# A change to a kernel

A Trainium2 kernel in Tile. Each change is traced through the code before it is run; then its result is given, and at the end why.

## The inputs

The reference program's inputs, by name, type and shape:

~~~text
x: float32 [16, 512, 512]
ctx_768: float32 [16, 120, 384]
g_xattn: float32 [1]
g_ffn: float32 [1]
L0_xattn_Wq: float32 [512, 512]
L0_xattn_bq: float32 [512]
L0_xattn_Wk: float32 [384, 512]
L0_xattn_bk: float32 [512]
L0_xattn_Wv: float32 [384, 512]
L0_xattn_bv: float32 [512]
L0_xattn_Wo: float32 [512, 512]
L0_xattn_bo: float32 [512]
L0_ffn_weight_q: int8 [512, 512]
L0_ffn_weight_scale: float32 [512]
L0_ffn_bias: float32 [512]
~~~

## The kernel

This version passes the check below.

~~~python
from contextlib import ExitStack
import concourse.bass as bass
import concourse.tile as tile
from concourse import mybir, bass_isa
from concourse.masks import make_identity
from concourse._compat import with_exitstack
FP = mybir.dt.float32
HP = mybir.dt.float16
I8 = mybir.dt.int8
I32 = mybir.dt.int32
AF = mybir.ActivationFunctionType
ALU = mybir.AluOpType
AX = mybir.AxisListType
PSUM = bass.MemoryType.PSUM
B, S, D, DC, KV = 16, 512, 512, 384, 120
NS = S // 128
NJ = 4
NG = 4
CQ = D // 128
CK = DC // 128
MAGIC = 12582912.0
PERIOD = 44.0
XBUFS = 5
QSBUFS = 4
XQ_SHARED = False
MSH = 2.0 ** -15
EXPMASK = 0x7F800000
@with_exitstack
def flamingo(ctx, tc, x, y, g_x, g_f, Wq, bq, Wk, bk, Wv, bv, Wo, bo, w8, wsc, fb, out):
    nc = tc.nc
    act, dve, pool, pe, sp = nc.scalar, nc.vector, nc.gpsimd, nc.tensor, nc.sync
    cp = ctx.enter_context(tc.tile_pool(name="const", bufs=1))
    xp = ctx.enter_context(tc.tile_pool(name="xp", bufs=XBUFS))
    fp = ctx.enter_context(tc.tile_pool(name="fp", bufs=2))
    ffp = ctx.enter_context(tc.tile_pool(name="ffp", bufs=4))
    hp = ctx.enter_context(tc.tile_pool(name="hp", bufs=1))
    qsp = ctx.enter_context(tc.tile_pool(name="qsp", bufs=QSBUFS))
    pp = ctx.enter_context(tc.tile_pool(name="pp", bufs=4))
    op = ctx.enter_context(tc.tile_pool(name="op", bufs=4))
    sm = ctx.enter_context(tc.tile_pool(name="sm", bufs=3))
    ps_s = ctx.enter_context(tc.tile_pool(name="ps_s", bufs=1, space=PSUM))
    ps_o = ctx.enter_context(tc.tile_pool(name="ps_o", bufs=1, space=PSUM))
    ps_g = ctx.enter_context(tc.tile_pool(name="ps_g", bufs=4, space=PSUM))
    x_v = x.rearrange("b (p s) d -> b p s d", s=NS)
    o_v = out.rearrange("b (p s) d -> b p s d", s=NS)
    xt = {}
    def load_x(b):
        xt[b] = xp.tile([128, NS, D], FP, tag="x", name=f"x{b}")
        sp.dma_start(out=xt[b], in_=x_v[b])
    load_x(0)
    wf_q = [pp.tile([128, 2, D], FP, tag="P", name=f"wfq{i}") for i in range(2)]
    for i in range(2):
        act.dma_start(out=wf_q[i], in_=Wq[256 * i : 256 * i + 256, :].rearrange("(c p) n -> p c n", p=128))
    bias3 = cp.tile([128, 3, NJ], FP)
    for i, v in enumerate((bq, bk, bv)):
        act.dma_start(out=bias3[:, i, :], in_=v.rearrange("(j p) -> p j", p=128))
    gates = cp.tile([128, 2], FP)
    act.dma_start(out=gates[:, 0:1], in_=g_x.partition_broadcast(128))
    act.dma_start(out=gates[:, 1:2], in_=g_f.partition_broadcast(128))
    tg = cp.tile([128, 2], FP)
    act.activation(tg, gates, AF.Tanh)
    mhalf = cp.tile([128, NS], FP)
    pool.memset(mhalf, -0.5)
    magic = cp.tile([128, 1], FP)
    pool.memset(magic, MAGIC)
    ident = cp.tile([128, 128], HP)
    make_identity(nc, ident)
    sel = cp.tile([KV, NG, 32], FP)
    pool.memset(sel, 0.0)
    for g in range(NG):
        pool.memset(sel[:, g].rearrange("p (a b) -> p a b", b=NG)[:, :, g : g + 1], 1.0)
    ks = [cp.tile([97, NG, NJ, KV], HP, name=f"ks{i}") for i in range(2)]
    kd = cp.tile([128, NJ, NG, KV], HP)
    pool.memset(kd, 0.0)
    yhl = cp.tile([128, 2, DC], HP)
    for i in range(2):
        pool.memset(ks[i][96:97], -(2.0 ** 15))
    pool.memset(yhl, 0.0)
    stat = cp.tile([128, 8], FP)
    sall = cp.tile([128, 8], FP)
    part = cp.tile([128, 8], FP)
    def amax(dst, src, ax):
        dve.tensor_reduce(dst, src, ax, ALU.max, apply_absolute_value=True)
    for i in range(2):
        amax(part[:, i : i + 1], wf_q[i], AX.XY)
    dve.tensor_tensor(stat[:, 0:1], part[:, 0:1], part[:, 1:2], ALU.max)
    amax(stat[:, 1:2], bias3[:, 0, :], AX.X)
    pool.partition_all_reduce(sall[:, 0:2], stat[:, 0:2], 128, bass_isa.ReduceOp.max)
    def pow2(dst, src):
        dve.tensor_scalar(dst, src, 1e-12, None, ALU.max)
        dve.tensor_single_scalar(dst.bitcast(I32), dst.bitcast(I32), EXPMASK, ALU.bitwise_and)
    tq = cp.tile([128, 1], FP)
    dve.scalar_tensor_tensor(tq, sall[:, 1:2], 1.0 / 512, sall[:, 0:1], ALU.mult, ALU.add)
    p_q = cp.tile([128, 1], FP)
    pow2(p_q, tq)
    s_q = cp.tile([128, 1], FP)
    dve.reciprocal(s_q, p_q)
    dve.tensor_scalar(s_q, s_q, 8.0, None, ALU.mult)
    bq4 = cp.tile([128, NJ], FP)
    dve.tensor_scalar(bq4, bias3[:, 0, :], s_q, 4.0, ALU.mult, ALU.mult)
    w_q = cp.tile([128, 2, CQ, D], HP)
    w_k = cp.tile([128, 2, CK, D], HP)
    w_v = cp.tile([128, 2, CK, D], HP)
    w_o = cp.tile([128, 2, CQ, D], HP)
    def split(wt, c0, n, src, s):
        act.activation(wt[:, 0, c0 : c0 + n, :], src, AF.Copy, scale=s)
        dve.scalar_tensor_tensor(
            wt[:, 1, c0 : c0 + n, :], src, s, wt[:, 0, c0 : c0 + n, :], ALU.mult, ALU.subtract
        )
    for i in range(2):
        split(w_q, 2 * i, 2, wf_q[i], s_q)
    y_f = y.rearrange("b k d -> (b k d)").rearrange("(p f) -> p f", p=128)
    NYF = B * KV * DC // 128
    yp = cp.tile([128, 6], FP)
    for i in range(6):
        yt = qsp.tile([128, NYF // 6], FP, tag="qs", name=f"ys{i}")
        sp.dma_start(out=yt, in_=y_f[:, i * (NYF // 6) : (i + 1) * (NYF // 6)])
        amax(yp[:, i : i + 1], yt, AX.X)
    amax(stat[:, 7:8], yp, AX.X)
    def load_k(w, nm):
        ts = [pp.tile([128, 2, D], FP, tag="P", name=f"wf{nm}{i}") for i in range(2)]
        act.dma_start(out=ts[0], in_=w[0:256, :].rearrange("(c p) n -> p c n", p=128))
        act.dma_start(out=ts[1][:, 0:1, :], in_=w[256:384, :].rearrange("(c p) n -> p c n", p=128))
        return ts
    wf_k = load_k(Wk, "k")
    wf_v = load_k(Wv, "v")
    for i, ts in ((2, wf_k), (4, wf_v)):
        amax(part[:, i : i + 1], ts[0], AX.XY)
        amax(part[:, i + 1 : i + 2], ts[1][:, 0, :], AX.X)
        dve.tensor_tensor(stat[:, i : i + 1], part[:, i : i + 1], part[:, i + 1 : i + 2], ALU.max)
    amax(stat[:, 3:4], bias3[:, 1, :], AX.X)
    amax(stat[:, 5:6], bias3[:, 2, :], AX.X)
    wf_o = [hp.tile([128, 2, D], FP, tag=t, name=f"wfo{i}") for i, t in enumerate(("oh", "ol"))]
    for j in range(NJ):
        for i in range(2):
            act.dma_start(
                out=wf_o[i][32 * j : 32 * j + 32],
                in_=Wo[128 * j + 64 * i : 128 * j + 64 * i + 64, :].rearrange("(g d) n -> d g n", d=32),
            )
    for i in range(2):
        amax(part[:, i : i + 1], wf_o[i], AX.XY)
    dve.tensor_tensor(stat[:, 6:7], part[:, 0:1], part[:, 1:2], ALU.max)
    pool.partition_all_reduce(sall[:, 2:8], stat[:, 2:8], 128, bass_isa.ReduceOp.max)
    pv = cp.tile([128, 6], FP)
    dve.tensor_scalar(pv[:, 0:1], sall[:, 2:3], 1e-12, None, ALU.max)
    dve.tensor_scalar(pv[:, 1:2], sall[:, 4:5], 1e-12, None, ALU.max)
    dve.tensor_scalar(pv[:, 2:4], sall[:, 6:8], 1e-12, None, ALU.max)
    ay = cp.tile([128, 1], FP)
    dve.tensor_scalar(ay, sall[:, 7:8], float(DC), None, ALU.mult)
    dve.scalar_tensor_tensor(pv[:, 4:5], sall[:, 2:3], ay, sall[:, 3:4], ALU.mult, ALU.add)
    dve.scalar_tensor_tensor(pv[:, 5:6], sall[:, 4:5], ay, sall[:, 5:6], ALU.mult, ALU.add)
    pow2(pv, pv)
    iv = cp.tile([128, 6], FP)
    dve.reciprocal(iv, pv)
    s8 = cp.tile([128, 4], FP)
    dve.tensor_scalar(s8, iv[:, 0:4], 8.0, None, ALU.mult)
    s_y = s8[:, 3:4]
    py64 = cp.tile([128, 1], FP)
    dve.tensor_scalar(py64, pv[:, 3:4], 1.0 / 64, None, ALU.mult)
    s_k = cp.tile([128, 1], FP)
    dve.tensor_scalar(s_k, iv[:, 4:5], 2.0 ** 9, None, ALU.mult)
    c_k = cp.tile([128, 1], FP)
    dve.scalar_tensor_tensor(c_k, pv[:, 0:1], py64, s_k, ALU.mult, ALU.mult)
    c_v = cp.tile([128, 1], FP)
    dve.tensor_tensor(c_v, pv[:, 1:2], py64, ALU.mult)
    bks = cp.tile([128, NJ], FP)
    dve.tensor_scalar(bks, bias3[:, 1, :], s_k, None, ALU.mult)
    s_o = cp.tile([128, 1], FP)
    dve.tensor_scalar(s_o, iv[:, 5:6], 2.0 ** 13, None, ALU.mult)
    c_o = cp.tile([128, 1], FP)
    dve.scalar_tensor_tensor(c_o, pv[:, 5:6], 2.0 ** -16, pv[:, 2:3], ALU.mult, ALU.mult)
    dve.tensor_tensor(c_o, c_o, tg[:, 0:1], ALU.mult)
    e_s = cp.tile([128, 1], FP)
    dve.scalar_tensor_tensor(e_s, pv[:, 4:5], (32.0 ** -0.5) / (32.0 * 512.0), p_q, ALU.mult, ALU.mult)
    split(w_k, 0, 2, wf_k[0], s8[:, 0:1])
    split(w_k, 2, 1, wf_k[1][:, 0:1, :], s8[:, 0:1])
    split(w_v, 0, 2, wf_v[0], s8[:, 1:2])
    split(w_v, 2, 1, wf_v[1][:, 0:1, :], s8[:, 1:2])
    for i in range(2):
        split(w_o, 2 * i, 2, wf_o[i], s8[:, 2:3])
    bvb = cp.tile([KV, D], FP)
    act.dma_start(out=bvb, in_=bv.partition_broadcast(KV))
    bob = cp.tile([128, D], FP)
    act.dma_start(out=bob, in_=bo.partition_broadcast(128))
    wsg = cp.tile([128, D], FP)
    act.dma_start(out=wsg, in_=wsc.partition_broadcast(128))
    fbb = cp.tile([128, D], FP)
    act.dma_start(out=fbb, in_=fb.partition_broadcast(128))
    dve.tensor_scalar(bob, bob, tg[:, 0:1], None, ALU.mult)
    dve.tensor_scalar(wsg, wsg, tg[:, 1:2], None, ALU.mult)
    dve.tensor_scalar(fbb, fbb, tg[:, 1:2], None, ALU.mult)
    w8t = pp.tile([128, CQ * D // 4], I32, tag="P", name="w8t")
    act.dma_start(out=w8t.rearrange("p (c n) -> p c n", c=CQ), in_=w8.rearrange("(c p) n -> p c n", p=128))
    w8h = pp.tile([128, CQ * D], HP, tag="P", name="w8h")
    pool.tensor_copy(w8h, w8t.bitcast(I8))
    w_f = cp.tile([128, CQ * CQ, 128], HP)
    sp.dma_start_transpose(w_f, w8h)
    w_fv = w_f.rearrange("p (o i) n -> p i o n", i=CQ)
    plan = []
    def at(t, f, *args):
        plan.append((t, len(plan), f, args))
    def rstd_of(mv, tagp):
        ve = sm.tile([128, NS], FP, tag=tagp + "ve", name="ve")
        pool.tensor_scalar(ve, mv[:, :, 1], 1e-5, None, ALU.add)
        r0 = sm.tile([128, NS], FP, tag=tagp + "r0", name="r0")
        pool.tensor_tensor(r0, ve, mhalf, ALU.pow)
        t = sm.tile([128, NS], FP, tag=tagp + "t", name="t")
        pool.tensor_tensor(t, r0, r0, ALU.mult)
        pool.tensor_tensor(t, t, ve, ALU.mult)
        pool.tensor_scalar(t, t, -0.5, 1.5, ALU.mult, ALU.add)
        return r0, t
    xT, V, QS, qhl, OT = {}, {}, {}, {}, {}
    def plan_A(b, T):
        box = {}
        def stats(s):
            if s == 0:
                box["st"] = sm.tile([128, NS, 6], FP, tag="st1", name="st1")
                box["mv"] = sm.tile([128, NS, 2], FP, tag="mv1", name="mv1")
            dve.bn_stats(box["st"][:, s, :], xt[b][:, s, :])
            dve.bn_aggr(box["mv"][:, s, :], box["st"][:, s, :])
        def scal1():
            box["rt"] = rstd_of(box["mv"], "a")
        def scal2():
            box["r4"] = sm.tile([128, NS], FP, tag="r4", name="r4")
            dve.scalar_tensor_tensor(box["r4"], box["rt"][0], 4.0, box["rt"][1], ALU.mult, ALU.mult)
        def norm(s):
            box["xf", s] = ffp.tile([128, D], FP, tag="f", name="xf")
            dve.tensor_scalar(
                box["xf", s], xt[b][:, s, :], box["mv"][:, s, 0:1], box["r4"][:, s : s + 1],
                ALU.subtract, ALU.mult,
            )
        def high(s):
            if s == 0:
                box["xh"] = hp.tile([128, NS, D], HP, tag="xh", name="xh")
            act.activation(box["xh"][:, s, :], box["xf", s], AF.Copy)
        def low(s):
            if s == 0:
                box["xl"] = hp.tile([128, NS, D], HP, tag="xl", name="xl")
            pool.tensor_tensor(box["xl"][:, s, :], box["xf", s], box["xh"][:, s, :], ALU.subtract)
        def addb(s):
            pool.tensor_tensor(xt[b][:, s, :], xt[b][:, s, :], bob, ALU.add)
        def tr(i):
            t = hp.tile([128, NS * CQ, 128], HP, tag=f"xT{i}", name=f"xT{i}")
            sp.dma_start_transpose(t, box[("xh", "xl")[i]].rearrange("p s d -> p (s d)"))
            xT[b, i] = t.rearrange("d (s c) p -> d c s p", c=CQ)
        if b:
            at(T - 66, load_x, b)
        for s in range(NS):
            at(T - 60 + s, stats, s)
        at(T - 55.9, scal1)
        at(T - 54.5, scal2)
        for s in range(NS):
            at(T - 54 + 2.5 * s, norm, s)
            at(T - 53.4 + 2.5 * s, high, s)
            at(T - 52.7 + 2.5 * s, low, s)
            at(T - 22 + 3 * s, addb, s)
        at(T - 44.5, tr, 0)
        at(T - 43.5, tr, 1)
    def plan_K(b, T):
        i = b % 2
        box = {}
        def ld():
            box["y"] = hp.tile([KV, DC], FP, tag="y", name="yt")
            sp.dma_start(out=box["y"], in_=y[b])
        def yhigh():
            act.activation(yhl[0:KV, 0, :], box["y"], AF.Copy, scale=s_y[0:KV])
        def ylow():
            dve.scalar_tensor_tensor(
                yhl[0:KV, 1, :], box["y"], s_y[0:KV], yhl[0:KV, 0, :], ALU.mult, ALU.subtract
            )
        def tr():
            box["yT"] = hp.tile([128, 2, CK, 128], HP, tag="yT", name="yT")
            sp.dma_start_transpose(
                box["yT"].rearrange("d h c p -> d (h c) p"), yhl.rearrange("p h d -> p (h d)")
            )
        def kproj():
            yT = box["yT"]
            pk = ps_g.tile([128, NJ, KV], FP, tag="g", name="pk")
            for j in range(NJ):
                n = 0
                for c in range(CK):
                    for (wi, yi) in ((0, 0), (0, 1), (1, 0)):
                        pe.matmul(
                            pk[:, j, :], w_k[:, wi, c, 128 * j : 128 * j + 128], yT[:, yi, c, 0:KV],
                            start=n == 0, stop=n == 3 * CK - 1,
                        )
                        n += 1
            box["pk"] = pk
        def kfull():
            box["kf"] = hp.tile([128, NJ, KV], FP, tag="kf", name="kf")
            dve.scalar_tensor_tensor(
                box["kf"], box["pk"], c_k, bks.unsqueeze(2).to_broadcast([128, NJ, KV]),
                ALU.mult, ALU.add,
            )
        def khigh():
            box["kh"] = hp.tile([128, NJ, KV], HP, tag="kh", name="kh")
            act.activation(box["kh"], box["kf"], AF.Copy)
        def klow():
            box["kl"] = hp.tile([128, NJ, KV], HP, tag="kl", name="kl")
            pool.tensor_tensor(box["kl"], box["kf"], box["kh"], ALU.subtract)
        def dkd(g):
            r = slice(32 * g, 32 * g + 32)
            sp.dma_start(out=kd[r, :, g, :], in_=box["kh"][r])
        def dks(g):
            r = slice(32 * g, 32 * g + 32)
            sp.dma_start(out=ks[i][0:32, g], in_=box["kh"][r])
            sp.dma_start(out=ks[i][32:64, g], in_=box["kh"][r])
            sp.dma_start(out=ks[i][64:96, g], in_=box["kl"][r])
        def vproj():
            yT = box["yT"]
            box["pv"] = pvv = ps_g.tile([KV, D], FP, tag="g", name="pvv")
            n = 0
            for c in range(CK):
                for (yi, wi) in ((0, 0), (0, 1), (1, 0)):
                    pe.matmul(
                        pvv, yT[:, yi, c, 0:KV], w_v[:, wi, c, :], start=n == 0, stop=n == 3 * CK - 1
                    )
                    n += 1
        def vfull():
            V[b] = fp.tile([KV, D], FP, tag="V", name="V")
            dve.scalar_tensor_tensor(V[b], box["pv"], c_v[0:KV], bvb, ALU.mult, ALU.add)
        at(T - 72, ld)
        at(T - 58, yhigh)
        at(T - 57, ylow)
        at(T - 56, tr)
        at(T - 52, kproj)
        at(T - 49.8, kfull)
        at(T - 49, khigh)
        at(T - 48.4, klow)
        for g in range(NG):
            at(T - 48.3 + 0.7 * g, dkd, g)
            at(T - 42 + 2 * g, dks, g)
        at(T - 14, vproj)
        at(T - 11.5, vfull)
    def plan_Q(b, T):
        box = {}
        def proj(j):
            box["p", j] = pq = ps_g.tile([128, S], FP, tag="g", name="pq")
            n = 0
            for c in range(CQ):
                for (wi, xi) in ((0, 0), (0, 1), (1, 0)):
                    pe.matmul(
                        pq.rearrange("p (s t) -> p s t", t=128),
                        w_q[:, wi, c, 128 * j : 128 * j + 128], xT[b, xi][:, c],
                        start=n == 0, stop=n == 3 * CQ - 1,
                    )
                    n += 1
        def high(j):
            if j == 0:
                qhl[b] = fp.tile([128, NJ, S], HP, tag="qh", name="qh")
            act.activation(qhl[b][:, j, :], box["p", j], AF.Identity, bias=bq4[:, j : j + 1])
        def low(j):
            if j == 0:
                box["ql"] = hp.tile([128, NJ, S], HP, tag="xl", name="ql")
            dve.scalar_tensor_tensor(
                box["ql"][:, j, :], box["p", j], bq4[:, j : j + 1], qhl[b][:, j, :],
                ALU.add, ALU.subtract,
            )
        def stack(g):
            t = qsp.tile([97, NJ, S], HP, tag="qs", name=f"qs{b}_{g}")
            QS[b, g] = t
            r = slice(32 * g, 32 * g + 32)
            sp.dma_start(out=t[0:32], in_=qhl[b][r])
            sp.dma_start(out=t[32:64], in_=box["ql"][r])
            sp.dma_start(out=t[64:96], in_=qhl[b][r])
        def mx(j, s):
            box["m", j, s] = pm = ps_g.tile([128, NG, KV], FP, tag="g", name="pm")
            pe.matmul(pm, qhl[b][:, j, 128 * s : 128 * s + 128], kd[:, j], start=True, stop=True)
        def red(j, s):
            if j == 0 and s == 0:
                box["M"] = sm.tile([128, NS, NG, NJ], FP, tag="M", name="M")
            dve.tensor_reduce(box["M"][:, s, :, j], box["m", j, s], AX.X, ALU.max)
        def mh():
            box["Mh"] = sm.tile([128, NS, NG * NJ], HP, tag="Mh", name="Mh")
            dve.tensor_scalar(box["Mh"], box["M"].rearrange("p s g j -> p s (g j)"), MSH, None, ALU.mult)
        def mt():
            box["pmt"] = pmt = ps_g.tile([16, S], FP, tag="g", name="pmt")
            for s in range(NS):
                pe.matmul(pmt[:, 128 * s : 128 * s + 128], box["Mh"][:, s, :], ident, start=True, stop=True)
        def me():
            box["mT"] = hp.tile([16, S], HP, tag="mT", name="mT")
            act.activation(box["mT"], box["pmt"], AF.Copy)
        def row(g):
            sp.dma_start(out=QS[b, g][96:97], in_=box["mT"][4 * g : 4 * g + 4, :])
        for j in range(NJ):
            t = T - 40 + 6.5 * j
            at(t, proj, j)
            at(t + 2.8, high, j)
            at(t + 3.5, low, j)
            for s in range(NS):
                at(t + 4 + 1.4 * s, mx, j, s)
                at(t + 4.4 + 1.4 * s, red, j, s)
        for g in range(NG):
            at(T - 16.3 + 2 * g, stack, g)
            at(T - 8.3 + 0.7 * g, row, g)
        at(T - 11.4, mh)
        at(T - 11.0, mt)
        at(T - 10.5, me)
    def plan_D(b, T):
        i = b % 2
        box = {}
        P = {}
        def sc(g, h):
            box["s", g, h] = pss = ps_s.tile([KV, 2, S], FP, tag="s", name="pss")
            for k in range(2):
                j = 2 * h + k
                pe.matmul(pss[:, k, :], ks[i][:, g, j, :], QS[b, g][:, j, :], start=True, stop=True)
        def ex(g, h):
            P[g, h] = pp.tile([KV, 2, S], FP, tag="P", name="P")
            act.activation(P[g, h], box["s", g, h], AF.Exp, scale=e_s[0:KV])
        def av(g):
            if g == 0:
                box["den"] = ps_o.tile([128, S], FP, tag="den", name="den")
            box["o"] = po = ps_o.tile([128, S], FP, tag="o", name="po")
            for j in range(NJ):
                r = slice(32 * j, 32 * j + 32)
                pe.matmul(po[r], V[b][:, 128 * j + 32 * g : 128 * j + 32 * g + 32],
                          P[g, j // 2][:, j % 2, :], start=True, stop=True, tile_position=(0, 32 * j))
            for j in range(NJ):
                r = slice(32 * j, 32 * j + 32)
                pe.matmul(box["den"][r], sel[:, g, :], P[g, j // 2][:, j % 2, :],
                          start=g == 0, stop=g == NG - 1, tile_position=(0, 32 * j))
        def ev(g):
            box["u", g] = op.tile([128, S], FP, tag="ou", name="ou")
            act.activation(box["u", g], box["o"], AF.Copy, scale=s_o)
        def rec():
            box["rc"] = hp.tile([128, S], FP, tag="rc", name="rc")
            dve.reciprocal(box["rc"], box["den"])
        def shuf(g):
            box["R", g] = ffp.tile([128, D], FP, tag="f", name="R")
            dve.stream_shuffle(box["R", g], box["rc"], [g] * 32)
        def mul(g):
            pool.tensor_tensor(box["u", g], box["u", g], box["R", g], ALU.mult)
        def high(g):
            if g == 0:
                OT[b, 0] = hp.tile([128, NG, S], HP, tag="oh", name="oh")
            act.activation(OT[b, 0][:, g, :], box["u", g], AF.Copy)
        def low(g):
            if g == 0:
                OT[b, 1] = hp.tile([128, NG, S], HP, tag="ol", name="ol")
            pool.tensor_tensor(OT[b, 1][:, g, :], box["u", g], OT[b, 0][:, g, :], ALU.subtract)
        for g in range(NG):
            for h in range(2):
                t = T + 5.5 * (2 * g + h)
                at(t, sc, g, h)
                at(t + 0.6, ex, g, h)
            at(T + 5.5 * (2 * g + 1) + 2.6, av, g)
            at(T + 5.5 * (2 * g + 1) + 4.7, ev, g)
            at(T + 46.8 + 2.0 * g, shuf, g)
            at(T + 47.5 + 2.5 * g, mul, g)
            at(T + 48.9 + 2.5 * g, high, g)
            at(T + 50.1 + 2.5 * g, low, g)
        at(T + 43.3, rec)
    def plan_W(b, T):
        box = {}
        def wo(s):
            box["w", s] = pw = ps_g.tile([128, D], FP, tag="g", name="pw")
            n = 0
            for g in range(NG):
                for (oi, wi) in ((0, 0), (0, 1), (1, 0)):
                    pe.matmul(pw, OT[b, oi][:, g, 128 * s : 128 * s + 128], w_o[:, wi, g, :],
                              start=n == 0, stop=n == 3 * NG - 1)
                    n += 1
        def res(s):
            x1 = xt[b][:, s, :]
            dve.scalar_tensor_tensor(x1, box["w", s], c_o, x1, ALU.mult, ALU.add)
            if s == 0:
                for k, n in (("st", 6), ("mv", 2)):
                    box[k] = sm.tile([128, NS, n], FP, tag=k + "2", name=k)
                for k in ("am", "nm"):
                    box[k] = sm.tile([128, NS], FP, tag=k, name=k)
            dve.bn_stats(box["st"][:, s, :], x1)
            dve.bn_aggr(box["mv"][:, s, :], box["st"][:, s, :])
        def neg(s):
            pool.tensor_scalar(box["nm"][:, s : s + 1], box["mv"][:, s, 0:1], -1.0, None, ALU.mult)
        def cen(s):
            if s == 0:
                box["xc"] = hp.tile([128, NS, D], FP, tag="xc", name="xc")
            act.activation(box["xc"][:, s, :], xt[b][:, s, :], AF.Identity, bias=box["nm"][:, s : s + 1])
        def mxa(s):
            amax(box["am"][:, s : s + 1], box["xc"][:, s, :], AX.X)
        def addb(s):
            pool.tensor_tensor(xt[b][:, s, :], xt[b][:, s, :], fbb, ALU.add)
        def scal1():
            r0, t = rstd_of(box["mv"], "w")
            box["r"] = sm.tile([128, NS], FP, tag="r2", name="r2")
            pool.tensor_tensor(box["r"], r0, t, ALU.mult)
        def scal2():
            a = sm.tile([128, NS], FP, tag="a2", name="a2")
            dve.tensor_tensor(a, box["am"], box["r"], ALU.mult)
            dve.tensor_scalar(a, a, 1e-6, None, ALU.max)
            box["xs"] = sm.tile([128, NS], FP, tag="xs", name="xs")
            pool.tensor_scalar(box["xs"], a, 1.0 / 127.0, None, ALU.mult)
            ra = sm.tile([128, NS], FP, tag="ra", name="ra")
            dve.reciprocal(ra, a)
            box["qs"] = sm.tile([128, NS], FP, tag="qsc", name="qsc")
            dve.scalar_tensor_tensor(box["qs"], ra, 127.0, box["r"], ALU.mult, ALU.mult)
        def quant(s):
            xc = box["xc"]
            act.activation(xc[:, s, :], xc[:, s, :], AF.Identity, bias=magic, scale=box["qs"][:, s : s + 1])
        def integ(s):
            if s == 0:
                box["q"] = hp.tile([128, NS, D], HP, tag="xT0" if XQ_SHARED else "xq", name="xq")
            dve.tensor_scalar(box["q"][:, s, :], box["xc"][:, s, :], MAGIC, None, ALU.subtract)
        def tr():
            box["T"] = hp.tile([128, NS * CQ, 128], HP, tag="xqT", name="xqT")
            sp.dma_start_transpose(box["T"], box["q"].rearrange("p s d -> p (s d)"))
        def ffn(s):
            box["f", s] = pf = ps_g.tile([128, D], FP, tag="g", name="pf")
            for c in range(CQ):
                pe.matmul(pf.rearrange("p (o n) -> p o n", n=128), box["T"][:, s * CQ + c, :],
                          w_fv[:, c], start=c == 0, stop=c == CQ - 1)
        def deq(s):
            box["t", s] = ffp.tile([128, D], FP, tag="f", name="t")
            dve.scalar_tensor_tensor(
                box["t", s], box["f", s], box["xs"][:, s : s + 1], wsg, ALU.mult, ALU.mult
            )
        def fin(s):
            pool.tensor_tensor(xt[b][:, s, :], xt[b][:, s, :], box["t", s], ALU.add)
        def store():
            sp.dma_start(out=o_v[b], in_=xt[b])
        for s in range(NS):
            t = T + 60 + 6.2 * s
            at(t, wo, s)
            at(t + 2.7, res, s)
            at(t + 4.1, neg, s)
            at(t + 4.3, cen, s)
            at(t + 5.0, mxa, s)
            at(T + 87 + 1.3 * s, addb, s)
            at(T + 86.7 + 0.9 * s, quant, s)
            at(T + 87.5 + 0.9 * s, integ, s)
            at(T + 95.5 + 4 * s, ffn, s)
            at(T + 96.6 + 4 * s, deq, s)
            at(T + 97.4 + 4 * s, fin, s)
        at(T + 83.2, scal1)
        at(T + 85.8, scal2)
        at(T + 91, tr)
        at(T + 111, store)
    for b in range(B):
        for p in (plan_A, plan_K, plan_Q, plan_D, plan_W):
            p(b, PERIOD * b)
    for _, _, f, args in sorted(plan, key=lambda p: p[:2]):
        f(*args)
_INS = [
    "x", "ctx_768", "g_xattn", "g_ffn", "L0_xattn_Wq", "L0_xattn_bq", "L0_xattn_Wk", "L0_xattn_bk",
    "L0_xattn_Wv", "L0_xattn_bv", "L0_xattn_Wo", "L0_xattn_bo", "L0_ffn_weight_q",
    "L0_ffn_weight_scale", "L0_ffn_bias",
]
def build(nc, args):
    with tile.TileContext(nc) as tc, tc.manual_schedule():
        flamingo(tc, *args)
def kernel(**inputs):
    import numpy as _np
    import concourse.bacc as _bacc
    from concourse.bass_utils import run_bass_kernel_spmd as _run
    nc = _bacc.Bacc("TRN2", target_bir_lowering=False, num_devices=1)
    arrays, args = {}, []
    for name in _INS:
        a = _np.ascontiguousarray(inputs[name])
        if a.dtype.itemsize == 1:
            a = a.view(_np.int32)
        arrays[f"in_{name}_dram"] = a
        args.append(
            nc.dram_tensor(f"in_{name}_dram", a.shape, mybir.dt.from_np(a.dtype), kind="ExternalInput").ap()
        )
    args.append(nc.dram_tensor("out_0_dram", (B, S, D), FP, kind="ExternalOutput").ap())
    build(nc, args)
    r = _run(nc, [arrays], core_ids=[0])
    return r.results[0]["out_0_dram"]
~~~

## The check

Each version is built for the chip and then run in the instruction-level simulator with its race detector on. The run must end, and the outputs must be finite and agree with the reference within bounds. A version can fail by a data race, a semaphore race, a deadlock, NaN or inf, wrong values, a read of memory that it has not written, or a refusal by the build. The simulator fills memory that was never written with NaN and refuses most reads of bytes that still belong to an earlier tile. Tile gives a tile its slot at its first write; tiles of one tag take their slots in the order in which the code first writes them, while other ready work may be reordered; a deadlock over slots is found when the kernel is built.

## Change 1, to the kernel above

~~~diff
--- before.py
+++ after.py
@@ -20,7 +20,8 @@
 CK = DC // 128
 MAGIC = 12582912.0
 PERIOD = 44.0
-XBUFS = 5
+PBUFS = 5
+XBUFS = 4
 QSBUFS = 4
 XQ_SHARED = False
 MSH = 2.0 ** -15
@@ -35,7 +36,7 @@
     ffp = ctx.enter_context(tc.tile_pool(name="ffp", bufs=4))
     hp = ctx.enter_context(tc.tile_pool(name="hp", bufs=1))
     qsp = ctx.enter_context(tc.tile_pool(name="qsp", bufs=QSBUFS))
-    pp = ctx.enter_context(tc.tile_pool(name="pp", bufs=4))
+    pp = ctx.enter_context(tc.tile_pool(name="pp", bufs=PBUFS))
     op = ctx.enter_context(tc.tile_pool(name="op", bufs=4))
     sm = ctx.enter_context(tc.tile_pool(name="sm", bufs=3))
     ps_s = ctx.enter_context(tc.tile_pool(name="ps_s", bufs=1, space=PSUM))
@@ -244,18 +245,18 @@
             sp.dma_start_transpose(t, box[("xh", "xl")[i]].rearrange("p s d -> p (s d)"))
             xT[b, i] = t.rearrange("d (s c) p -> d c s p", c=CQ)
         if b:
-            at(T - 66, load_x, b)
+            at(T - 54, load_x, b)
         for s in range(NS):
-            at(T - 60 + s, stats, s)
-        at(T - 55.9, scal1)
-        at(T - 54.5, scal2)
+            at(T - 47 + s, stats, s)
+        at(T - 42.9, scal1)
+        at(T - 41.5, scal2)
         for s in range(NS):
-            at(T - 54 + 2.5 * s, norm, s)
-            at(T - 53.4 + 2.5 * s, high, s)
-            at(T - 52.7 + 2.5 * s, low, s)
-            at(T - 22 + 3 * s, addb, s)
-        at(T - 44.5, tr, 0)
-        at(T - 43.5, tr, 1)
+            at(T - 41.4 + 2 * s, norm, s)
+            at(T - 40.9 + 2 * s, high, s)
+            at(T - 40.3 + 2 * s, low, s)
+            at(T - 12 + 3 * s, addb, s)
+        at(T - 33, tr, 0)
+        at(T - 32, tr, 1)
     def plan_K(b, T):
         i = b % 2
         box = {}
@@ -319,19 +320,19 @@
         def vfull():
             V[b] = fp.tile([KV, D], FP, tag="V", name="V")
             dve.scalar_tensor_tensor(V[b], box["pv"], c_v[0:KV], bvb, ALU.mult, ALU.add)
-        at(T - 72, ld)
-        at(T - 58, yhigh)
-        at(T - 57, ylow)
-        at(T - 56, tr)
-        at(T - 52, kproj)
-        at(T - 49.8, kfull)
-        at(T - 49, khigh)
-        at(T - 48.4, klow)
+        at(T - 60, ld)
+        at(T - 52, yhigh)
+        at(T - 51, ylow)
+        at(T - 50, tr)
+        at(T - 43.9, kproj)
+        at(T - 41.8, kfull)
+        at(T - 41, khigh)
+        at(T - 40.4, klow)
         for g in range(NG):
-            at(T - 48.3 + 0.7 * g, dkd, g)
-            at(T - 42 + 2 * g, dks, g)
-        at(T - 14, vproj)
-        at(T - 11.5, vfull)
+            at(T - 40 + 0.7 * g, dkd, g)
+            at(T - 30 + 2 * g, dks, g)
+        at(T + 0.1, vproj)
+        at(T + 2.2, vfull)
     def plan_Q(b, T):
         box = {}
         def proj(j):
@@ -383,19 +384,20 @@
         def row(g):
             sp.dma_start(out=QS[b, g][96:97], in_=box["mT"][4 * g : 4 * g + 4, :])
         for j in range(NJ):
-            t = T - 40 + 6.5 * j
+            t = T - 27 + 2.7 * j
             at(t, proj, j)
-            at(t + 2.8, high, j)
-            at(t + 3.5, low, j)
+            at(t + 2.7, high, j)
+            at(t + 3.4, low, j)
             for s in range(NS):
-                at(t + 4 + 1.4 * s, mx, j, s)
-                at(t + 4.4 + 1.4 * s, red, j, s)
+                n = NS * j + s
+                at(T - 23 + 1.1 * n, mx, j, s)
+                at(T - 22.6 + 1.1 * n, red, j, s)
         for g in range(NG):
-            at(T - 16.3 + 2 * g, stack, g)
-            at(T - 8.3 + 0.7 * g, row, g)
-        at(T - 11.4, mh)
-        at(T - 11.0, mt)
-        at(T - 10.5, me)
+            at(T - 14.5 + 2 * g, stack, g)
+            at(T - 4.2 + 0.7 * g, row, g)
+        at(T - 5.6, mh)
+        at(T - 5.4, mt)
+        at(T - 4.9, me)
     def plan_D(b, T):
         i = b % 2
         box = {}
@@ -441,16 +443,16 @@
             pool.tensor_tensor(OT[b, 1][:, g, :], box["u", g], OT[b, 0][:, g, :], ALU.subtract)
         for g in range(NG):
             for h in range(2):
-                t = T + 5.5 * (2 * g + h)
+                t = T + 3 + 1.8 * (2 * g + h)
                 at(t, sc, g, h)
                 at(t + 0.6, ex, g, h)
-            at(T + 5.5 * (2 * g + 1) + 2.6, av, g)
-            at(T + 5.5 * (2 * g + 1) + 4.7, ev, g)
-            at(T + 46.8 + 2.0 * g, shuf, g)
-            at(T + 47.5 + 2.5 * g, mul, g)
-            at(T + 48.9 + 2.5 * g, high, g)
-            at(T + 50.1 + 2.5 * g, low, g)
-        at(T + 43.3, rec)
+            at(t + 1.6, av, g)
+            at(t + 3.6, ev, g)
+            at(T + 22.5 + 0.7 * g, shuf, g)
+            at(T + 23.2 + 2.4 * g, mul, g)
+            at(T + 24.4 + 2.4 * g, high, g)
+            at(T + 25.7 + 2.4 * g, low, g)
+        at(T + 19, rec)
     def plan_W(b, T):
         box = {}
         def wo(s):
@@ -520,22 +522,22 @@
         def store():
             sp.dma_start(out=o_v[b], in_=xt[b])
         for s in range(NS):
-            t = T + 60 + 6.2 * s
+            t = T + 31 + 2.8 * s
             at(t, wo, s)
             at(t + 2.7, res, s)
             at(t + 4.1, neg, s)
             at(t + 4.3, cen, s)
             at(t + 5.0, mxa, s)
-            at(T + 87 + 1.3 * s, addb, s)
-            at(T + 86.7 + 0.9 * s, quant, s)
-            at(T + 87.5 + 0.9 * s, integ, s)
-            at(T + 95.5 + 4 * s, ffn, s)
-            at(T + 96.6 + 4 * s, deq, s)
-            at(T + 97.4 + 4 * s, fin, s)
-        at(T + 83.2, scal1)
-        at(T + 85.8, scal2)
-        at(T + 91, tr)
-        at(T + 111, store)
+            at(T + 49 + 1.3 * s, addb, s)
+            at(T + 47 + 0.8 * s, quant, s)
+            at(T + 47.8 + 0.8 * s, integ, s)
+            at(T + 71 + 1 * s, ffn, s)
+            at(T + 72 + 1 * s, deq, s)
+            at(T + 72.8 + 1.3 * s, fin, s)
+        at(T + 44.3, scal1)
+        at(T + 45.8, scal2)
+        at(T + 51, tr)
+        at(T + 80, store)
     for b in range(B):
         for p in (plan_A, plan_K, plan_Q, plan_D, plan_W):
             p(b, PERIOD * b)
@@ -547,7 +549,7 @@
     "L0_ffn_weight_scale", "L0_ffn_bias",
 ]
 def build(nc, args):
-    with tile.TileContext(nc) as tc, tc.manual_schedule():
+    with tile.TileContext(nc, schedule_with_timeline_sim=True) as tc:
         flamingo(tc, *args)
 def kernel(**inputs):
     import numpy as _np
~~~

### Trace

1. Hunks in the diff's order, with T = 44b.
   - Constants: XBUFS 5 to 4, new PBUFS = 5.
   - Pool `pp`: bufs 4 to 5, tag "P".
   - plan_A: `load_x` at T-54, stats, norm, high, low, addb and the two transposes move (tags x, f, xh, xl, xT0, xT1, sm tags).
   - plan_K: `ld` to `dks` move, and `vproj`/`vfull` go to T+0.1 and T+2.2 (tags y, yT, kf, kh, kl, V, PSUM g; consts yhl, kd, ks).
   - plan_Q: proj, high, low, mx, red, stack, row, mh, mt, me move (qh, xl, qs, M, mT, g).
   - plan_D: sc, ex, av, ev, shuf, mul, high, low, rec move (s, o, den, ou, rc, f, oh, ol, P).
   - plan_W: wo through store move (g, xc, xq, xqT, f, x).
   - build: `manual_schedule()` is replaced by `schedule_with_timeline_sim=True`.

2. Space. An x tile is NS*D*4 = 8192 bytes per partition and a P tile is 2*512*4 = 4096. The net change is -8192 + 4096, so SBUF use shrinks. PSUM is unchanged: s takes 2 banks, o and den take one each, g takes 4, for 8 in all.

3. Tag x with 4 slots. `load_x(b)` is at T-54 and the last use, `store`, at T+80. The fifth tile, x(b+4), is first written at T+176-54 = T+122, after that store. With b = 0, x4 loads at 122 and store 0 is at 80. Closed by `at(T + 80, store)`.

4. plan_A order. Stats run at T-47..-44, scal1 at -42.9, scal2 at -41.5, norm(0) at -41.4, low(3) at -40.3+6 = -34.3, and the transposes at -33 and -32. Each producer precedes its consumer. Tag xl is shared with ql: ql is first written at T-27+3.4 = T-23.6, after the T-32 transpose. Its last stack is at T-8.5, and the next xl is at T+44-40.3 = T+3.7. No inversion here.

5. Tag yT has one slot. `tr` writes yT(b) at T-50, and `vproj(b)` now reads it at T+0.1. yT(b+1) is first written at T+44-50 = T-6, earlier in the code than that read. Does this form a cycle? The transpose waits for the release by vproj(b). vproj(b) needs yT(b), w_v and a g slot, and the g tiles written before it do not use yT(b+1), unless `kproj(b+1)` precedes it. kproj(b+1) is at 44(b+1)-43.9, nominally the same T+0.1.
   - For b = 0 the values are 0.1 and 44-43.9 = 0.1000000000000014, so vproj comes first.
   - For b = 1 both round to the same double near 44.1; in the 64..128 range (b = 2) a rounding tie goes to even and is equal again. Larger ranges also agree.
   - Equal times sort by `len(plan)`, and vproj(b) was entered earlier.
   So pvv(b) takes its g slot before pk(b+1). With ready work free to be reordered, the transpose merely waits and no cycle is found.

6. plan_K remainder. kfull is at -41.8, khigh -41, klow -40.4, dkd -40..-37.9, dks -30..-24. The next kh comes at T+3, after dks. kd is rewritten for b+1 at T+4, and mx(b) last reads it at T-23+16.5 = T-6.5. Tile orders that write behind the read. V is written at T+2.2 and first read by av(0) at T+6.4. These hold.

7. plan_Q. high(j) is at T-24.3+2.7j and mx(j,0) at T-23+4.4j; for j = 3 that is -16.2 before -9.8. The last red is at -22.6+16.5 = -6.1, before mh at -5.6. Stacks at -14.5..-8.5 follow low(3) at -15.5. Rows at -4.2..-2.1 precede sc at T+3, so all 97 partitions of qs are written before the matmul. qs is freed at T+15.6 and next written at T+29.5.

8. plan_D, first half. sc n is at 3+1.8n, with ex 0.6 later and the next sc 1.8 later. Does `at(t + 1.6, av, g)` use the right t? It keeps the h = 1 value, so av(g) is at 6.4+3.6g, after ex(g,1) at 6.0+3.6g. ev(g) at 8.4+3.6g precedes av(g+1) at 10+3.6g. rec at 19 follows av(3) at 17.2. Tag f: R at 22.5..24.6, and mul ends at 30.4. The previous batch's t(s) tiles fall at 28, 29, 30, 31, each after mul(0..3) at 23.2, 25.6, 28.0, 30.4. No slot is lost.

9. plan_D to plan_W. `at(T + 24.4 + 2.4 * g, high, g)` writes `OT[b, 0][:, g, :]` at T+24.4, 26.8, 29.2, 31.6. `at(T + 25.7 + 2.4 * g, low, g)` writes `OT[b, 1][:, g, :]` at T+25.7, 28.1, 30.5, 32.9. `t = T + 31 + 2.8 * s; at(t, wo, s)` puts wo(0) at T+31. Its body runs `for g in range(NG)` and reads `OT[b, oi][:, g, 0:128]` for oi 0 and 1.
   For b = 0 the sorted order is low(2) 30.5, wo(0) 31, high(3) 31.6, low(3) 32.9. Thus wo(0) is traced while slice g = 3 of both oh and ol has no write by that tile.
   Could dependency tracking rescue it? Dependencies follow code order, so high(3) becomes a write after wo(0)'s read; no edge makes wo(0) wait for it. The reordering scheduler keeps that edge direction.
   The bytes in slot oh/ol for g = 3 belong to the earlier tile: `wf_o` for b = 0, the previous OT for later b. Before the change wo(0) was at T+60 and low(3) at T+57.6.

10. Remaining places. wo(1) at T+33.8 follows low(3) at 32.9, so only s = 0 is hit, in every batch. res(3) at 42.1 precedes scal1 at 44.3; mxa(3) at 44.4 precedes scal2 at 45.8. integ(3) at 50.2 precedes tr at 51. ffn at 71..74 comes before the next xqT at T+95. fin ends at 76.7, before store at 80. On tag g no tile's release depends on a later g tile.

11. Weighing. The yT inversion only delays a transpose, because vproj(b) stays ahead of kproj(b+1). The certain fault is wo(0) reading group 3 of OT before high(3) and low(3) write it, on every schedule and already at b = 0. The read touches bytes that the current tile never wrote and that hold an earlier tile's data, which the check refuses before any output comparison. The forecast is a failure as a read of unwritten or foreign bytes.

Verdict before the run: it reads memory that it has not written, or goes out of bounds (chance of passing: 4 in 100).

### Result

The version read memory that it had not written, or went out of bounds.

~~~text
RuntimeError: Attempt to read data for sbuf tensor oh_788 (id: 131) accessed memory that's potentially conflicting with
  - wfo0_191 (line 134, id: 42)
~~~

## Trying a fix

Step 9 found it: `oh_788` is `OT[0, 0]`, and `wfo0_191` is the earlier tile in that slot. `wo(0)` must be traced after `high(3)` and `low(3)`. Starting the projections at T+33 supplies this; spacing 2.4 still keeps `mxa(3)` before `scal2`.

~~~diff
--- before.py
+++ after.py
@@ -523,5 +523,5 @@
             sp.dma_start(out=o_v[b], in_=xt[b])
         for s in range(NS):
-            t = T + 31 + 2.8 * s
+            t = T + 33 + 2.4 * s
             at(t, wo, s)
             at(t + 2.7, res, s)
~~~

`low(3)` is at T+32.9 and `wo(0)` now at T+33, so all four groups of both halves are written first. `res(3)` falls at 42.9 before `scal1` at 44.3, and `mxa(3)` at 45.2 before `scal2` at 45.8. `cen(3)` at 44.5 precedes `addb` at 49. Space is unchanged. The altered order on tag g shows no cycle; an unseen race or another read hidden by this early stop remains the risk, but success is likely. Chance of passing: 87 in 100.

The patched version passed the check.

The run confirms that moving `wo` behind `low(3)` removes the refused read; the patched version was not run on a chip. The patch cures the fault: T+33 against T+32.9 puts all eight group writes before the first read in code order. It gives up only the planned start at T+31 and the 2.8 spacing; `wo(3)` goes from T+39.4 to T+40.2. Another place to mend is the plan of `high` and `low`: `wo(0)` could stay at T+31 if `high(3)` and `low(3)` were traced before it. That was not tried.

## Why change 1 failed

The rule is that Tile derives dependencies from the access history in code order: a read traced before its write gets no edge from that write, and the write only waits for the read. The language's account and the run support it.

Before the change, `low(3)` at T+57.6 and `wo(0)` at T+60 left a margin of 2.4 in the plan. It put the writes first in code order, and from that order Tile derived the dependencies that protected `wo(0)`.

A chip would be harmed too (not run): the matmul would take old Wo bytes, or the previous batch's values, as group 3.

The trace in hindsight. Step 9 decided it, and its order of events holds.

Step 8 is false in one number: "after ex(g,1) at 6.0+3.6g". With t = T+3+1.8(2g+1), ex(g,1) is at T+5.4+3.6g. The order it supports still holds, since av(g) is at T+6.4+3.6g.

Step 10's claim that only s = 0 is hit holds on a recount. Step 5's tie between vproj and kproj is left unchanged in the patched version, and that version met no deadlock. Step 11 named no second fault, and the run showed none.

To carry over. When call times in a plan are compressed, compare the first consumer's time with the last producer's for every slice the consumer loops over, because in Tile a read traced before its write gets no dependency on that write.
